# A change to a kernel

A Trainium2 kernel in raw Bass. Each change is traced through the code before it is run; then its result is given, and at the end why.

## The inputs

From the reference program:

~~~python
kernel_name = 'mk_pixart_seq_d4_seqx_r4_4a2764'
~~~

The reference program's inputs, by name, type and shape:

~~~text
x: float32 [2, 1024, 256]
cond_1024: float32 [2, 256]
ctx_1024: float32 [2, 77, 256]
mask_BxS2_bf1: bool [2, 77]
mask_SxS_bk0: bool [1024, 1024]
L0_xcond_adaLN_W: float32 [256, 2304]
L0_xcond_adaLN_b: float32 [2304]
L0_xcond_norm1_w: float32 [256]
L0_xcond_qkv_W: float32 [256, 768]
L0_xcond_attn_out_W: float32 [256, 256]
L0_xcond_normc_w: float32 [256]
L0_xcond_cq_W: float32 [256, 256]
L0_xcond_ck_W: float32 [256, 256]
L0_xcond_cv_W: float32 [256, 256]
L0_xcond_co_W: float32 [256, 256]
L0_xcond_norm2_w: float32 [256]
L0_xcond_mlp_W1: float32 [256, 1024]
L0_xcond_mlp_b1: float32 [1024]
L0_xcond_mlp_W2: float32 [1024, 256]
L0_xcond_mlp_b2: float32 [256]
L1_xcond_W_mod: float32 [256, 1536]
L1_xcond_b_mod: float32 [1536]
L1_xcond_W_qkv: float32 [256, 768]
L1_xcond_b_qkv: float32 [768]
L1_xcond_W_proj: float32 [256, 256]
L1_xcond_b_proj: float32 [256]
L1_xcond_W_qc: float32 [256, 256]
L1_xcond_b_qc: float32 [256]
L1_xcond_W_kvc: float32 [256, 512]
L1_xcond_b_kvc: float32 [512]
L1_xcond_W_cproj: float32 [256, 256]
L1_xcond_b_cproj: float32 [256]
L1_xcond_W_mlp1: float32 [256, 1024]
L1_xcond_b_mlp1: float32 [1024]
L1_xcond_W_mlp2: float32 [1024, 256]
L1_xcond_b_mlp2: float32 [256]
L2_xcond_w_ada: float32 [256, 2304]
L2_xcond_b_ada: float32 [2304]
L2_xcond_w_qkv: float32 [256, 768]
L2_xcond_b_qkv: float32 [768]
L2_xcond_w_so: float32 [256, 256]
L2_xcond_b_so: float32 [256]
L2_xcond_w_q: float32 [256, 256]
L2_xcond_b_q: float32 [256]
L2_xcond_w_kv: float32 [256, 512]
L2_xcond_b_kv: float32 [512]
L2_xcond_w_co: float32 [256, 256]
L2_xcond_b_co: float32 [256]
L2_xcond_w_m1: float32 [256, 2048]
L2_xcond_b_m1: float32 [2048]
L2_xcond_w_m2: float32 [1024, 256]
L2_xcond_b_m2: float32 [256]
L3_xcond_ln1_w: float32 [512, 256]
L3_xcond_ln1_b: float32 [512]
L3_xcond_ln2_w: float32 [512, 256]
L3_xcond_ln2_b: float32 [512]
L3_xcond_ln3_w: float32 [512, 256]
L3_xcond_ln3_b: float32 [512]
L3_xcond_qkv_w: float32 [768, 256]
L3_xcond_sa_out_w: float32 [256, 256]
L3_xcond_q_w: float32 [256, 256]
L3_xcond_k_w: float32 [256, 256]
L3_xcond_v_w: float32 [256, 256]
L3_xcond_ca_out_w: float32 [256, 256]
L3_xcond_ffn_w1: float32 [1024, 256]
L3_xcond_ffn_b1: float32 [1024]
L3_xcond_ffn_w2: float32 [256, 1024]
L3_xcond_ffn_b2: float32 [256]
~~~

## The kernel

This version passes the check below. Parts that the changes do not touch are left out, as marked.

~~~python
from contextlib import ExitStack
import numpy as np
import concourse.bass as bass
from concourse import mybir
BATCH, TOKENS, FEAT = 2, 1024, 256
HEADS, HEAD = 16, 16
CTX = 77
HIDDEN = 1024
TOPK = 16
WINDOW, SHIFT = 128, 64
P = 128
KF = FEAT // P
TILES = TOKENS // P
GROUP = 4
GROUPS = HEADS // GROUP
BLOCK = 512
BLOCKS = TOKENS // BLOCK
PARTS = 6 * HEAD
ROWS = PARTS + 3
PART_OF = {"q": (0, 0, 0, 1, 1, 2), "k": (0, 1, 2, 0, 1, 0)}
VCOLS = 2 * HEAD
A_SLOTS, B_SLOTS, RING = 2, 3, 3
LEAD = 10
NEG = -float(2.0 ** 100)
GONE = -3.0e38
LAYERS = [
# ... lines 27 to 35 left out
NORMS = [(l, i) for l, cfg in enumerate(LAYERS) for i in range(3) if cfg["norms"][i] is not None]
NCOLS = len(NORMS) * 2 * KF
class Step(dict):
    def __getattr__(self, name):
        return self[name]
    def __setattr__(self, name, value):
        self[name] = value
def plan():
# ... lines 44 to 52 left out
    filled = [0] * RING
    def take(kind, n=1):
        count[kind] += n
        return count[kind] - n
    def add(kind, **kw):
        s = Step(kind=kind, **kw)
        steps.append(s)
        return s
    def norm_steps(l, i, b):
        n = take("stats")
        add("stats", l=l, i=i, b=b, stats=n, xadd=added[b])
        for blk in range(BLOCKS):
            s = add("norm", l=l, i=i, b=b, blk=blk, b0=take("b", KF), xn=take("xn"), stats=n)
            turned.append(s.b0 + KF)
            s.xn_b = turned[-3] if len(turned) > 2 else 0
        return s.b0 + KF - 1
    def project(l, which, b, hh, blk, ht, rope, whiches_cross):
        s = add("project", l=l, which=which, b=b, hh=hh, blk=blk, ht=ht, bn=take("b"), rope=rope,
                split=take("split"), width=BLOCK, cross=whiches_cross,
                before=projected[which] // BLOCKS)
        projected[which] += 1
        return s
    def rotate(s):
        if s.rope:
            s.an = take("a")
            add("rotate", of=s)
        add("split", of=s)
        if s.blk == BLOCKS - 1:
            buf = s.which
            take(buf)
            add("scratch", of=s)
    def attention(l, cross, ht):
        cfg = LAYERS[l]
        kind = "cross" if cross else cfg["kind"]
        select = cross and cfg["kind"] == "window"
        direct = kind != "full"
        whiches = ("q",) if cross else ("q", "k")
# ... lines 90 to 98 left out
        def projection_items(b, hh):
            return [("project", b, hh, w, blk) for w in whiches for blk in range(BLOCKS)]
# ... lines 101 to 127 left out
        def do_first():
# ... lines 129 to 144 left out
            if item[0] == "load":
# ... lines 146 to 148 left out
                filled[g.slot] += len(whiches)
# ... lines 150 to 164 left out
        def run_first(units, until=None):
            nonlocal pos
            done = 0
            while pos < len(first):
                if until is not None:
                    if until in emitted:
                        return
                elif done >= units:
                    if first[pos][0] not in ("max", "project", "flush"):
                        return
                done += do_first()
# ... lines 176 to 185 left out
        def tick():
            for item in list(late):
                item[0] -= 1
                if item[0] <= 0:
                    late.remove(item)
                    item[1]()
# ... lines 192 to 205 left out
        def turn_topk():
            nonlocal pending
            k = unturned.pop(0)
            k.bn = take("b", 2)
            add("topk_turn", of=k)
            if k.t == TILES // BLOCKS // 2 - 1:
                k.of.last_b = count["b"] - 1
                pending = k.of
                emit_pv()
                if k.of.qh == BLOCKS - 1:
                    end_of(k.g)
        unturned = []
        units = []
        def end_of(g):
            g.ost_last = count["ost"] - 1
            g.pv_last = count["pv"] - 1
            if g.g % 2 == 1:
                out_of(g)
        def out_of(g):
            s = add("dense", l=l, b=g.b, hh=g.g // 2, n=take("od"), ost=g.ost_last, akind=kind)
            late.append([1, lambda: add("reciprocal", of=s)])
            late.append([3 if kind == "full" else 2, lambda: add("normalise", of=s)])
            if g.g == GROUPS - 1:
                def out():
                    for u in range(TILES // 2):
                        add("out", l=l, cross=cross, b=g.b, u=u, an=take("a"), od=count["od"], xadd=take("xadd"),
                            gate=gates_seen)
                        added[g.b] = count["xadd"]
                late.append([6 if kind == "full" else 3, out])
# ... lines 235 to 298 left out
        for hh in range(KF):
# ... lines 300 to 317 left out
        def down(h):
            for u in range(BLOCK // P // 2):
                add("down", l=l, b=h.b, blk=h.blk, u=u, an=take("a"), xadd=take("xadd"), par=h.par,
                    hid_b=h.hid_b, hid_a=h.hid_a, gate=gates_seen)
                added[h.b] = count["xadd"]
            if l == len(LAYERS) - 1:
                add("store", b=h.b, blk=h.blk, xadd=count["xadd"])
# ... lines 325 to 337 left out
def blocks_kernel(nc, ins, out):
    f32, bf16, u8 = mybir.dt.float32, mybir.dt.bfloat16, mybir.dt.uint8
    ALU, ACT, AX = mybir.AluOpType, mybir.ActivationFunctionType, mybir.AxisListType
    steps, total = plan()
    ctx = ExitStack()
    with ctx:
        def sb(name, shape, dt=f32):
            return ctx.enter_context(nc.sbuf_tensor(name, shape, dt))
        def sem(name):
            return ctx.enter_context(nc.semaphore(name))
        X = sb("x_tok", [P, BATCH * TILES, FEAT])
        HT = sb("h_feat", [P, KF, BATCH, TOKENS])
        RINGS = sb("rings", [P, 2, RING * GROUP * TOKENS // 2])
        Q6 = RINGS[:, 0, :].bitcast(bf16).rearrange("p (s h t) -> p s h t", s=RING, h=GROUP)
        K6 = RINGS[:, 1, :].bitcast(bf16).rearrange("p (s h t) -> p s h t", s=RING, h=GROUP)
        KC = RINGS[:, 1, :].bitcast(bf16).rearrange("p (s t) -> p s t", s=RING)[:, :, 0:HEADS * 80]\
            .rearrange("p s (h t) -> p s h t", t=80)
        WORK = sb("work", [P, 5120])
        RAW = WORK[:, 0:1024].rearrange("p (s t) -> p s t", s=2)
        ROT = WORK[:, 1024:1536]
        CTN = WORK[:, 1536:1536 + KF * BATCH * CTX].rearrange("p (k t) -> p k t", k=KF)
        SPLIT = {w: WORK[:, o:o + 1536].bitcast(bf16).rearrange("p (j t) -> p j t", j=3)
                 for w, o in (("q", 2048), ("k", 3584))}
        HID = [RINGS[:, 0, 0:4096].rearrange("p (j t) -> p j t", j=HIDDEN // P),
               WORK[:, 0:4096].rearrange("p (j t) -> p j t", j=HIDDEN // P)]
        VA = sb("v_and_ones", [P, TILES, HEADS, VCOLS])
        PT = sb("probs", [P, 2, GROUP, BLOCK])
        XN = PT[:, 0, :, :].rearrange("p (s c) t -> p s (c t)", s=2).rearrange("p s (c t) -> p s c t", t=FEAT)
        OST = sb("out_stage", [P, 2, BLOCK])
        DEN = sb("denominators", [P, TOKENS])
        GW = DEN[:, 0:KF * FEAT].rearrange("p (k f) -> p k f", k=KF)
        WR = sb("w_mlp", [P, 8192])
        MASKT = WR[:, 0:4096].bitcast(bf16).rearrange("p (t q) -> p t q", t=TILES)
        MASKQ = WR[:, 4096:8192].bitcast(bf16).rearrange("p (t q) -> p t q", t=TILES)
        W2 = WR[:, 4096:6144].rearrange("p (k f) -> p k f", k=HIDDEN // P)
        ROPE_L3 = WR[:, 6144:8192].rearrange("p (c t) -> p c t", c=2)
        NSC = 2 * GROUP * CTX
        TS = WR[:, 6144:6144 + 2 * NSC].rearrange("p (s i k) -> p s i k", s=2, k=CTX)
        EX = RINGS[:, 1, 4096:4096 + 3 * NSC].rearrange("p (s i k) -> p s i k", s=3, k=CTX)
        EW = WR[:, 0:3072].rearrange("p (s k) -> p s k", s=3)
        S3 = RINGS[:, 1, 4096:4096 + 2 * NSC].rearrange("p (s i k) -> p s i k", s=2, k=CTX)
        EP = [m.rearrange("p (i k) -> p i k", k=CTX) for m in
              (WR[:, 6144 + 2 * NSC:6144 + 3 * NSC], RINGS[:, 1, 4096 + 2 * NSC:4096 + 3 * NSC])]
        WQKV = sb("w_qkv", [P, KF, 3 * FEAT])
        WO = sb("w_out", [P, KF, FEAT])
        WCQ = sb("w_cross_q", [P, KF, FEAT])
        WCKV = sb("w_cross_kv", [P, KF, 2 * FEAT])
        MISC = sb("rope0_or_context", [P, 1024])
        ROPE_L0 = MISC[:, :].rearrange("p (c t) -> p c t", c=2)
        CTOK = MISC[0:CTX, 0:512].rearrange("p (b f) -> p b f", b=BATCH)
        CNRM = MISC[0:CTX, 512:1024].rearrange("p (b f) -> p b f", b=BATCH)
        GB = sb("gates", [P, BATCH, 2, FEAT])
        TMP = sb("branch_out", [P, 2, FEAT])
        BB = sb("row_biases", [P, 3, FEAT])
        CTXT = sb("ctx_feat", [P, KF, BATCH * CTX])
        IDF = sb("ident_f", [P, P])
        IDB = sb("ident_b", [P, P], bf16)
        ROTM = sb("rot_matrix", [P, P])
        COND = sb("cond", [P, 2, KF, BATCH])
        MODC = sb("mod_cols", [P, NCOLS, BATCH])
        MODB = sb("mod_bias_and_weight", [P, 2, NCOLS])
        COLS = sb("bias_cols", [P, 4, 24])
        STAT = sb("bn_stats", [P, TILES, 6])
        MV = sb("mean_var", [P, BATCH, TILES, 2])
        RSTD = sb("rstd", [P, BATCH, TILES])
        NM = sb("row_max", [P, 2, GROUP * TILES])
        NT = sb("neg_max", [GROUP * TILES, 2, P])
        MS = sb("neg_max_parts", [GROUP * TILES, 2, 3, P], bf16)
        JUNK = sb("masked_scores", [P, TOKENS], bf16)
        M8 = WORK[:, 1848:1976].rearrange("p (s i k) -> p s i k", s=2, k=8)
        M8B = WORK[:, 1976:2040].rearrange("p (i k) -> p i k", k=8)
        MROW = WORK[0:1, 1848:1848 + CTX].bitcast(bf16).rearrange("p (b t) -> p b t", b=BATCH)
        MCOL = sb("kv_mask_col", [CTX, BATCH])
        ONE = WORK[0:1, 1928:1928 + P // 2].bitcast(bf16)
        PA = ctx.enter_context(nc.psum_tensor("ring_a", [P, A_SLOTS, 1024], f32))
        PB = ctx.enter_context(nc.psum_tensor("ring_b", [P, B_SLOTS, BLOCK], f32))
        PC = ctx.enter_context(nc.psum_tensor("ring_c", [P, BLOCK], f32))
        QK_SCR = {w: nc.dram_tensor(f"scr_{w}", [BATCH, HEADS, 6, HEAD, TOKENS], bf16, kind="Internal").ap()
                  for w in "qk"}
        KC_SCR = nc.dram_tensor("scr_ctx_k", [HEADS, 6, HEAD, BATCH * CTX], bf16, kind="Internal").ap()
        MX_SCR = nc.dram_tensor("scr_max", [2, 3, GROUP * TILES, P], bf16, kind="Internal").ap()
        R_SCR = nc.dram_tensor("scr_recip", [2, 8, TOKENS], f32, kind="Internal").ap()
        O_SCR = nc.dram_tensor("scr_out", [BATCH, HEADS, VCOLS, TOKENS], f32, kind="Internal").ap()
        a_full, a_evac = sem("ring_a_filled"), sem("ring_a_evacuated")
# ... lines 422 to 425 left out
        cond_ready, mod_ready, setup_dve = sem("cond_silu"), sem("mod_cols_ready"), sem("dve_setup_done")
        k_ones, mask_ready = sem("k_ones_ready"), sem("mask_bias_ready")
        w_in = {n: sem("in_" + n) for n in ("qkv", "o", "cq", "ckv", "w1", "w2", "gate", "rows", "misc", "rope3")}
        stats_ready, rstd_ready, xn_ready, xn_used = sem("stats_ready"), sem("roots_ready"), sem("xn_ready"), sem("xn_used")
        split_done = sem("split_done")
        scr_in = {w: sem("scratch_written_" + w) for w in "qk"}
        kc_in = sem("context_keys_in")
        ring_in = [sem(f"ring_loaded_{i}") for i in range(RING)]
        max_split, mx_out = sem("max_parts_ready"), sem("max_parts_out")
        max_in = [sem(f"max_rows_in_{i}") for i in range(RING)]
# ... lines 436 to 442 left out
        def bcast(ap, n):
            return ap.unsqueeze(1).broadcast_to([ap.shape[0], n, ap.shape[-1]])
        def w1_view(l):
            n = 2 * HIDDEN if LAYERS[l]["act"] == "swiglu" else HIDDEN
            return WR[:, 0:KF * n].rearrange("p (k f) -> p k f", k=KF)
        def mod_col(l, i, s, kf):
            return (NORMS.index((l, i)) * 2 + s) * KF + kf
        rope_of = {0: ROPE_L0, 3: ROPE_L3}
        def rope_cols(s, c):
            t = rope_of[s.l][:, c, :]
            if s.which == "ck":
                return bcast(t[:, 0:CTX], BATCH)
            at = (s.blk * BLOCK) % s.rope
            return t[:, at:at + BLOCK]
        def tok_view(ap, s):
            return ap[:, 0:s.width].rearrange("p (b t) -> p b t", b=BATCH) if s.which == "ck" else ap[:, 0:s.width]
        def keys_of(g):
            return CTX if g.cross else P
        block = ctx.enter_context(nc.Block())
        @block.sync
        def _(sp):
            def weight(name, dst, src):
                sp.dma_start(dst, src).then_inc(w_in[name], 16)
            def kp(w):
                return w.rearrange("(k p) f -> p k f", p=P)
            def row(v):
                return v.rearrange("(o f) -> o f", o=1).broadcast_to([P, v.shape[0]])
# ... lines 470 to 476 left out
            MODW = RINGS[:, :, :].rearrange("p a t -> p (a t)")[:, 0:KF * NCOLS // KF * FEAT]\
# ... lines 478 to 495 left out
            for s in steps:
# ... lines 497 to 519 left out
                elif s.kind == "scratch":
                    s = s.of
                    sp.wait_ge(split_done, s.split + 1)
                    for j, part in enumerate(PART_OF[s.which]):
                        sp.dma_start(QK_SCR[s.which][s.b, s.hh * 8:s.hh * 8 + 8, j], SPLIT[s.which][:, part, :])\
                            .then_inc(scr_in[s.which], 16)
                elif s.kind == "ctx_scratch":
                    s = s.of
                    sp.wait_ge(split_done, s.split + 1)
                    for j, part in enumerate(PART_OF["k"]):
                        sp.dma_start(KC_SCR[s.hh * 8:s.hh * 8 + 8, j], SPLIT["k"][:, part, 0:BATCH * CTX])\
                            .then_inc(scr_in["k"], 16)
                elif s.kind == "ctx_load":
                    sp.wait_ge(scr_in["k"], 96 * s.written)
                    sp.wait_ge(pv_done, s.pv)
                    for b in range(BATCH):
                        sp.dma_start(KC[0:PARTS, b, :, 0:CTX],
                                     KC_SCR[:, :, :, b * CTX:(b + 1) * CTX].rearrange("h j d t -> (j d) h t"))\
                            .then_inc(kc_in, 16)
                elif s.kind == "load":
                    g = s.g
                    if g.before is not None:
                        sp.wait_ge(pv_done, g.before.pv_last + 1)
                    for w, ring in (("q", Q6), ("k", K6)):
                        if w in g.written:
                            sp.wait_ge(scr_in[w], 96 * g.written[w])
                            sp.dma_start(ring[0:PARTS, g.slot], QK_SCR[w][g.b, g.g * GROUP:(g.g + 1) * GROUP]
                                         .rearrange("h j d t -> (j d) h t")).then_inc(ring_in[g.slot], 16)
# ... lines 548 to 588 left out
        def _(pe):
            def need_a(n):
                if n >= A_SLOTS:
                    pe.wait_ge(a_evac, n - A_SLOTS + 1)
                return PA[:, n % A_SLOTS, :]
            def need_b(n):
                if n >= B_SLOTS:
                    pe.wait_ge(b_evac, n - B_SLOTS + 1)
                return PB[:, n % B_SLOTS, :]
            mm = nc.tensor.matmul
            MODW = RINGS[:, :, :].rearrange("p a t -> p (a t)")[:, 0:KF * NCOLS // KF * FEAT]\
                .rearrange("p (k e f) -> p k e f", k=KF, e=NCOLS // KF)
            pe.wait_ge(cond_ready, 1)
            pe.wait_ge(modw_in, 16 * 2 * len(NORMS))
# ... lines 603 to 612 left out
            for s in steps:
# ... lines 614 to 680 left out
                elif s.kind in ("first", "topk"):
                    g = s.g
                    pe.wait_ge(ring_in[g.slot], 16 * g.filled)
                    if g.cross:
                        pe.wait_ge(kc_in, 32 * (g.l + 1))
                    ps = need_a(s.an)
                    if g.akind == "full":
                        h, t = s.u // TILES, s.u % TILES
                        for half in range(2):
                            last = mm(ps[:, half * BLOCK:(half + 1) * BLOCK], Q6[0:PARTS, g.slot, h, t * P:(t + 1) * P],
                                      K6[0:PARTS, g.slot, h, half * BLOCK:(half + 1) * BLOCK], start=True, stop=True)
                    elif g.akind == "window":
                        for i in range(8):
                            h, w = 2 * s.t + i // 4, s.qh * BLOCK + i % 4 * P
                            last = mm(ps[:, i * P:(i + 1) * P], Q6[0:PARTS, g.slot, h, w:w + P],
                                      K6[0:PARTS, g.slot, h, w:w + P], start=True, stop=True)
                    else:
# ... lines 698 to 700 left out
                        for t in range(2):
                            for h in range(GROUP):
                                at = t * BLOCK + h * P
                                tok = (pair * 2 + t) * P
                                masked = LAYERS[g.l]["mask"]
                                if masked:
                                    mm(ps[:, at:at + CTX], ONE[0:1, :], MROW[0:1, g.b, :], start=True, stop=False)
                                last = mm(ps[:, at:at + CTX], Q6[0:PARTS, g.slot, h, tok:tok + P],
                                          KC[0:PARTS, g.b, g.g * GROUP + h, 0:CTX], start=not masked, stop=True)
                    last.then_inc(a_full, 1)
                elif s.kind == "max":
                    pe.wait_ge(a_evac, s.g.last_a + 1)
                    nc.tensor.transpose(need_b(s.g.max_b)[0:GROUP * TILES, 0:P], NM[:, s.m % 2, :], IDF[:])\
                        .then_inc(b_full, 1)
                elif s.kind == "scores":
                    s, h0, bn = s.of, s.h0, s.bn
                    g = s.g
                    pe.wait_ge(max_in[g.slot], 16 * g.max_filled)
                    pe.wait_ge(k_ones, g.l + 1)
                    if LAYERS[g.l]["mask"]:
                        pe.wait_ge(mask_ready, 4)
                    q0 = s.qh * BLOCK
                    for h in (h0, h0 + 1):
# ... lines 724 to 727 left out
                        last = mm(ps[:, :], K6[0:ROWS, g.slot, h, s.kt * P:(s.kt + 1) * P],
                                  Q6[0:ROWS, g.slot, h, q0:q0 + BLOCK], start=not masked, stop=True)
                        last.then_inc(b_full, 1)
                elif s.kind == "topk_turn":
                    k = s.of
                    pe.wait_ge(tk_exp, k.n + 1)
                    for t in range(2):
                        ps = need_b(k.bn + t)
                        for i in range(4):
# ... lines 737 to 739 left out
                            else:
                                e = EP[k.sel % 2] if k.g.select else EX[:, k.n % 3]
                                last = nc.tensor.transpose(ps[0:CTX, i * P:(i + 1) * P], e[:, t * GROUP + i, :], IDF[:])
                        last.then_inc(b_full, 1)
                elif s.kind == "pv":
                    s = s.of
                    g, n = s.g, keys_of(s.g)
                    pe.wait_ge(b_evac, s.last_b + 1)
                    pe.wait_ge(a_evac, s.v_a + 1)
                    if s.kt == 0 and s.cn:
                        pe.wait_ge(c_evac, s.cn)
                    for h in range(GROUP):
                        o = PC[VCOLS * h:VCOLS * (h + 1), :]
# ... lines 753 to 794 left out
        def _(act):
            def from_b(n):
                act.wait_ge(b_full, n + 1)
                return PB[:, n % B_SLOTS, :]
# ... lines 799 to 802 left out
            for s in steps:
# ... lines 804 to 825 left out
                elif s.kind == "project":
# ... lines 827 to 833 left out
                    if not s.rope:
                        buf = s.which[-1]
                        if s.before:
                            act.wait_ge(scr_in[buf], 96 * s.before)
                        f(SPLIT[buf][:, 0, s.blk * BLOCK:s.blk * BLOCK + s.width], ps[:, 0:s.width], ACT.Identity,
                          bias=COLS[:, s.l, col:col + 1], scale=0.25 if s.which == "q" else 1.0).then_inc(b_evac, 1)
                elif s.kind == "max":
                    ps = from_b(s.g.max_b)
# ... lines 842 to 881 left out
        def _(dve):
            chain = [0]
            def link(ins_):
                chain[0] += 1
                ins_.then_inc(dve_step, 1)
                dve.wait_ge(dve_step, chain[0])
            def from_a(n):
                dve.wait_ge(a_full, n + 1)
                return PA[:, n % A_SLOTS, :]
            v = nc.vector
            def variance(var, eps):
                v.tensor_scalar(var, var, eps, None, ALU.add).then_inc(stats_ready, 1)
            def rstd(y, var, t, n):
                dve.wait_ge(rstd_ready, n + 1)
                link(v.reciprocal(y, y))
                link(v.tensor_tensor(t, y, y, ALU.mult))
                link(v.tensor_tensor(t, t, var, ALU.mult))
                link(v.tensor_scalar(t, t, -0.5, 1.5, ALU.mult, ALU.add))
                link(v.tensor_tensor(y, y, t, ALU.mult))
            v.memset(VA[:], 1.0).then_inc(setup_dve, 1)
            v.memset(ONE, 1.0).then_inc(setup_dve, 1)
            dve.wait_ge(consts_in, 16 * 7)
            link(v.tensor_copy(IDB[:], IDF[:]))
            link(v.tensor_scalar(COLS[:, :, 0:2], COLS[:, :, 0:2], 0.25, None, ALU.mult))
# ... lines 906 to 919 left out
            for s in steps:
# ... lines 921 to 964 left out
                elif s.kind == "split":
# ... lines 966 to 968 left out
                    parts = SPLIT[buf][:, :, s.blk * BLOCK:s.blk * BLOCK + s.width]
                    dve.wait_ge(b_evac, s.bn + 1)
                    if s.before:
                        dve.wait_ge(scr_in[buf], 96 * s.before)
                    if s.rope:
                        if s.l == 3:
                            dve.wait_ge(w_in["rope3"], 16)
                        ps = from_a(s.an)
                        v.tensor_tensor(tok_view(ROT, s), tok_view(ps, s), rope_cols(s, 1), ALU.mult).then_inc(a_evac, 1)
                        rv = tok_view(RAW[:, s.split % 2, :], s)
                        link(v.tensor_tensor(rv, rv, rope_cols(s, 0), ALU.mult))
                        dve.wait_ge(a_evac, s.an + 1)
                        link(v.tensor_tensor(r, r, ROT[:, 0:s.width], ALU.add))
                        link(v.tensor_copy(parts[:, 0, :], r))
                    link(v.tensor_tensor(r, r, parts[:, 0, :], ALU.subtract))
                    link(v.tensor_copy(parts[:, 1, :], r))
                    v.tensor_tensor(parts[:, 2, :], r, parts[:, 1, :], ALU.subtract).then_inc(split_done, 1)
# ... lines 986 to 997 left out
                elif s.kind == "first":
                    g = s.g
                    ps = from_a(s.an)
                    if g.akind == "full" and LAYERS[g.l]["mask"]:
                        dve.wait_ge(mask_ready, 4)
                        h, t = s.u // TILES, s.u % TILES
                        dve.wait_ge(a_evac, s.an)
                        v.tensor_tensor_reduce(out=JUNK[:], in0=ps, in1=MASKQ[:, t, :], scale=1.0, scalar=-3.4e38,
                                               op0=ALU.add, op1=ALU.max, accum_out=NM[:, g.m % 2, s.u:s.u + 1])\
                            .then_inc(a_evac, 1)
                    else:
                        v.tensor_reduce(NM[:, g.m % 2, s.u:s.u + 1], ps, AX.X, ALU.max).then_inc(a_evac, 1)
# ... lines 1010 to 1069 left out
        def _(pool):
            chain = [0]
            def link(ins_):
                chain[0] += 1
                ins_.then_inc(pool_step, 1)
                pool.wait_ge(pool_step, chain[0])
            g_ = nc.gpsimd
            pool.wait_ge(mask_in, 64)
            raw = PT[:, :, :, :].rearrange("p s h t -> p (s h t)")
            for n, (dst, src) in enumerate(((MASKT, raw[:, 0:2048].bitcast(u8).rearrange("p (t q) -> p t q", t=TILES)),
                             (MASKQ, raw[:, 2048:4096].bitcast(u8).rearrange("p (t q) -> p t q", t=TILES)),
                             (MROW.rearrange("p b t -> p (b t)"), JUNK[0:1, 0:BATCH * CTX // 2].bitcast(u8)),
                             (MCOL[:], JUNK[0:CTX, 512:512 + BATCH // 2].bitcast(u8)))):
                (g_.tensor_scalar(dst, src, -1.0, -NEG, ALU.add, ALU.mult)
                 .then_inc(mask_ready, 1))
                pool.wait_ge(mask_ready, n + 1)
            pool.wait_ge(a_evac, 1)
            g_.memset(K6[PARTS:P, :, :, :], 1.0).then_inc(k_ones, 1)
            pool.wait_ge(k_ones, 1)
            for s in steps:
                if s.kind == "gate":
                    if s.l < 3 and s.i == 2:
                        pool.wait_ge(x_add, s.xadd)
                        g_.memset(K6[PARTS:P, 2, :, :], 1.0).then_inc(k_ones, 1)
                        pool.wait_ge(k_ones, s.l + 2)
                elif s.kind == "max":
                    p2 = s.m % 2
                    pool.wait_ge(b_evac, s.g.max_b + 1)
                    r, parts = NT[:, p2, :], MS[:, p2]
                    link(g_.tensor_copy(parts[:, 0, :], r))
                    link(g_.tensor_tensor(out=r, in0=r, in1=parts[:, 0, :], op=ALU.subtract))
                    link(g_.tensor_copy(parts[:, 1, :], r))
                    g_.tensor_tensor(out=parts[:, 2, :], in0=r, in1=parts[:, 1, :], op=ALU.subtract)\
                        .then_inc(max_split, 1)
                    pool.wait_ge(max_split, s.m + 1)
                    pool.dma_start(MX_SCR[p2].rearrange("j r t -> r j t"), MS[:, p2]).then_inc(mx_out, 16)
                    pool.wait_ge(mx_out, 16 * (s.m + 1))
                    pool.dma_start(Q6[PARTS:ROWS, s.g.slot].rearrange("p h t -> p (h t)"),
                                   MX_SCR[p2].rearrange("j r t -> j (r t)")).then_inc(max_in[s.g.slot], 16)
                elif s.kind == "topk" and s.g.select:
                    p2 = s.sel % 2
                    pool.wait_ge(tk_sel, s.sel + 1)
                    link(g_.tensor_scalar(S3[:, p2], S3[:, p2], GONE * 0.9, -1.0e30, ALU.is_gt, ALU.mult))
                    if s.reuse is not None:
# ... lines 1114 to 1128 left out
def kernel(**inputs):
# ... lines 1130 to 1134 left out
    def cols(v):
        return v.reshape(-1, P).T
    def rope_table(n, repeat):
        inv = 1.0 / 10000.0 ** (np.arange(0, HEAD, 2, dtype=f32) / f32(HEAD))
        ang = np.outer(np.concatenate([inv, inv]), np.arange(n, dtype=f32)).astype(f32)
        sign = np.concatenate([-np.ones(HEAD // 2), np.ones(HEAD // 2)])[:, None]
        return np.stack([np.tile(np.cos(ang), (8, 1)), np.tile(np.sin(ang) * sign, (8, 1))], 1).astype(f32)
# ... lines 1142 to 1144 left out
    L = {l: (lambda n, l=l: a[f"L{l}_xcond_{n}"]) for l in range(4)}
# ... lines 1146 to 1204 left out
    for name, v in d.items():
        v = np.ascontiguousarray(v)
        arrays["in_" + name] = v
        aps[name] = nc.dram_tensor("in_" + name, v.shape, mybir.dt.from_np(v.dtype), kind="ExternalInput").ap()
    out = nc.dram_tensor("out_x", (BATCH, TOKENS, FEAT), mybir.dt.float32, kind="ExternalOutput").ap()
# ... lines 1210 to 1213 left out
~~~

## The check

Each version is built for the chip and then run in the instruction-level simulator with its race detector on. The run must end, and the outputs must be finite and agree with the reference within bounds. A version can fail by a data race, a semaphore race, a deadlock, NaN or inf, wrong values, a read of memory that it has not written, or a refusal by the build. The simulator fills memory that was never written with NaN and refuses most reads of bytes that still belong to an earlier tile.

## Change 1, to the kernel above

~~~diff
--- before.py
+++ after.py
@@ -15,10 +15,15 @@
 GROUPS = HEADS // GROUP
 BLOCK = 512
 BLOCKS = TOKENS // BLOCK
-PARTS = 6 * HEAD
-ROWS = PARTS + 3
-PART_OF = {"q": (0, 0, 0, 1, 1, 2), "k": (0, 1, 2, 0, 1, 0)}
+SIDES = 2
+SIDE = P // SIDES
+PAIRS = GROUP // SIDES
+PARTS = 3 * HEAD
+ROWS = PARTS + 2
+PART_OF = {"q": (0, 0, 1), "k": (0, 1, 0)}
 VCOLS = 2 * HEAD
+VUSED = HEAD + 4
+CKEYS = 80
 A_SLOTS, B_SLOTS, RING = 2, 3, 3
 LEAD = 10
 NEG = -float(2.0 ** 100)
@@ -40,6 +45,8 @@
         return self[name]
     def __setattr__(self, name, value):
         self[name] = value
+def first_unit(u):
+    return u // (SIDES * TILES), u % SIDES, u % (SIDES * TILES) // SIDES
 def plan():
     steps = []
     count = dict(m=0, a=1, b=0, c=0, split=0, pv=0, xn=0, xadd=0, group=0, q=0, k=0, od=0, gate=0,
@@ -146,7 +153,7 @@
                 g = item[1]
                 g.written = {w: count[w] for w in whiches}
                 g.before = all_groups[g.n - RING] if g.n >= RING else None
-                filled[g.slot] += len(whiches)
+                filled[g.slot] += SIDES * len(whiches)
                 g.filled = filled[g.slot]
                 add("load", g=g)
                 return 0
@@ -336,7 +343,7 @@
         down(pend)
     return steps, count
 def blocks_kernel(nc, ins, out):
-    f32, bf16, u8 = mybir.dt.float32, mybir.dt.bfloat16, mybir.dt.uint8
+    f32, f32r, bf16, u8 = mybir.dt.float32, mybir.dt.float32r, mybir.dt.bfloat16, mybir.dt.uint8
     ALU, ACT, AX = mybir.AluOpType, mybir.ActivationFunctionType, mybir.AxisListType
     steps, total = plan()
     ctx = ExitStack()
@@ -347,20 +354,20 @@
             return ctx.enter_context(nc.semaphore(name))
         X = sb("x_tok", [P, BATCH * TILES, FEAT])
         HT = sb("h_feat", [P, KF, BATCH, TOKENS])
-        RINGS = sb("rings", [P, 2, RING * GROUP * TOKENS // 2])
-        Q6 = RINGS[:, 0, :].bitcast(bf16).rearrange("p (s h t) -> p s h t", s=RING, h=GROUP)
-        K6 = RINGS[:, 1, :].bitcast(bf16).rearrange("p (s h t) -> p s h t", s=RING, h=GROUP)
-        KC = RINGS[:, 1, :].bitcast(bf16).rearrange("p (s t) -> p s t", s=RING)[:, :, 0:HEADS * 80]\
-            .rearrange("p s (h t) -> p s h t", t=80)
-        WORK = sb("work", [P, 5120])
+        slots_at = nc.sbuf_base
+        RINGS = sb("rings", [P, 2, RING * PAIRS * TOKENS])
+        QK = nc.alloc_sbuf_tensor_at("score_operands", [P, 2, RING, PAIRS * TOKENS], f32r, offset=slots_at)
+        QS, KS = (QK[:, w].rearrange("p s (h t) -> p s h t", h=PAIRS) for w in range(2))
+        KC = QK[:, 1, :, 0:HEADS // SIDES * CKEYS].rearrange("p s (h t) -> p s h t", t=CKEYS)
+        WORK = sb("work", [P, 6144])
         RAW = WORK[:, 0:1024].rearrange("p (s t) -> p s t", s=2)
         ROT = WORK[:, 1024:1536]
         CTN = WORK[:, 1536:1536 + KF * BATCH * CTX].rearrange("p (k t) -> p k t", k=KF)
-        SPLIT = {w: WORK[:, o:o + 1536].bitcast(bf16).rearrange("p (j t) -> p j t", j=3)
-                 for w, o in (("q", 2048), ("k", 3584))}
+        SPLIT = {w: WORK[:, o:o + 2048].bitcast(f32r).rearrange("p (j t) -> p j t", j=2)
+                 for w, o in (("q", 2048), ("k", 4096))}
         HID = [RINGS[:, 0, 0:4096].rearrange("p (j t) -> p j t", j=HIDDEN // P),
                WORK[:, 0:4096].rearrange("p (j t) -> p j t", j=HIDDEN // P)]
-        VA = sb("v_and_ones", [P, TILES, HEADS, VCOLS])
+        VA = sb("v_and_ones", [P, TILES, HEADS, VUSED])
         PT = sb("probs", [P, 2, GROUP, BLOCK])
         XN = PT[:, 0, :, :].rearrange("p (s c) t -> p s (c t)", s=2).rearrange("p s (c t) -> p s c t", t=FEAT)
         OST = sb("out_stage", [P, 2, BLOCK])
@@ -402,20 +409,20 @@
         RSTD = sb("rstd", [P, BATCH, TILES])
         NM = sb("row_max", [P, 2, GROUP * TILES])
         NT = sb("neg_max", [GROUP * TILES, 2, P])
-        MS = sb("neg_max_parts", [GROUP * TILES, 2, 3, P], bf16)
+        MS = sb("neg_max_parts", [GROUP * TILES, 2, 2, P], f32r)
         JUNK = sb("masked_scores", [P, TOKENS], bf16)
         M8 = WORK[:, 1848:1976].rearrange("p (s i k) -> p s i k", s=2, k=8)
         M8B = WORK[:, 1976:2040].rearrange("p (i k) -> p i k", k=8)
-        MROW = WORK[0:1, 1848:1848 + CTX].bitcast(bf16).rearrange("p (b t) -> p b t", b=BATCH)
+        MROW = WORK[0:1, 1848:1848 + CKEYS].bitcast(bf16).rearrange("p (b t) -> p b t", b=BATCH)
         MCOL = sb("kv_mask_col", [CTX, BATCH])
         ONE = WORK[0:1, 1928:1928 + P // 2].bitcast(bf16)
         PA = ctx.enter_context(nc.psum_tensor("ring_a", [P, A_SLOTS, 1024], f32))
         PB = ctx.enter_context(nc.psum_tensor("ring_b", [P, B_SLOTS, BLOCK], f32))
         PC = ctx.enter_context(nc.psum_tensor("ring_c", [P, BLOCK], f32))
-        QK_SCR = {w: nc.dram_tensor(f"scr_{w}", [BATCH, HEADS, 6, HEAD, TOKENS], bf16, kind="Internal").ap()
+        QK_SCR = {w: nc.dram_tensor(f"scr_{w}", [BATCH, HEADS, 3, HEAD, TOKENS], f32, kind="Internal").ap()
                   for w in "qk"}
-        KC_SCR = nc.dram_tensor("scr_ctx_k", [HEADS, 6, HEAD, BATCH * CTX], bf16, kind="Internal").ap()
-        MX_SCR = nc.dram_tensor("scr_max", [2, 3, GROUP * TILES, P], bf16, kind="Internal").ap()
+        KC_SCR = nc.dram_tensor("scr_ctx_k", [HEADS, 3, HEAD, BATCH * CTX], f32, kind="Internal").ap()
+        MX_SCR = nc.dram_tensor("scr_max", [2, 2, GROUP * TILES, P], f32, kind="Internal").ap()
         R_SCR = nc.dram_tensor("scr_recip", [2, 8, TOKENS], f32, kind="Internal").ap()
         O_SCR = nc.dram_tensor("scr_out", [BATCH, HEADS, VCOLS, TOKENS], f32, kind="Internal").ap()
         a_full, a_evac = sem("ring_a_filled"), sem("ring_a_evacuated")
@@ -456,6 +463,8 @@
             return t[:, at:at + BLOCK]
         def tok_view(ap, s):
             return ap[:, 0:s.width].rearrange("p (b t) -> p b t", b=BATCH) if s.which == "ck" else ap[:, 0:s.width]
+        def rows_of(side, n):
+            return slice(SIDE * side, SIDE * side + n)
         def keys_of(g):
             return CTX if g.cross else P
         block = ctx.enter_context(nc.Block())
@@ -521,30 +530,35 @@
                     s = s.of
                     sp.wait_ge(split_done, s.split + 1)
                     for j, part in enumerate(PART_OF[s.which]):
-                        sp.dma_start(QK_SCR[s.which][s.b, s.hh * 8:s.hh * 8 + 8, j], SPLIT[s.which][:, part, :])\
+                        sp.dma_start(QK_SCR[s.which][s.b, s.hh * 8:s.hh * 8 + 8, j], SPLIT[s.which][:, part, :].bitcast(f32))\
                             .then_inc(scr_in[s.which], 16)
                 elif s.kind == "ctx_scratch":
                     s = s.of
                     sp.wait_ge(split_done, s.split + 1)
                     for j, part in enumerate(PART_OF["k"]):
-                        sp.dma_start(KC_SCR[s.hh * 8:s.hh * 8 + 8, j], SPLIT["k"][:, part, 0:BATCH * CTX])\
+                        sp.dma_start(KC_SCR[s.hh * 8:s.hh * 8 + 8, j], SPLIT["k"][:, part, 0:BATCH * CTX].bitcast(f32))\
                             .then_inc(scr_in["k"], 16)
                 elif s.kind == "ctx_load":
-                    sp.wait_ge(scr_in["k"], 96 * s.written)
+                    sp.wait_ge(scr_in["k"], 48 * s.written)
                     sp.wait_ge(pv_done, s.pv)
                     for b in range(BATCH):
-                        sp.dma_start(KC[0:PARTS, b, :, 0:CTX],
-                                     KC_SCR[:, :, :, b * CTX:(b + 1) * CTX].rearrange("h j d t -> (j d) h t"))\
-                            .then_inc(kc_in, 16)
+                        for side in range(SIDES):
+                            sp.dma_start(KC[rows_of(side, PARTS), b, :, 0:CTX].bitcast(f32),
+                                         KC_SCR[side::SIDES, :, :, b * CTX:(b + 1) * CTX]
+                                         .rearrange("h j d t -> (j d) h t")).then_inc(kc_in, 16)
                 elif s.kind == "load":
                     g = s.g
                     if g.before is not None:
                         sp.wait_ge(pv_done, g.before.pv_last + 1)
-                    for w, ring in (("q", Q6), ("k", K6)):
+                    if not g.cross:
+                        sp.wait_ge(k_ones, g.l + 1)
+                    for w, ring in (("q", QS), ("k", KS)):
                         if w in g.written:
-                            sp.wait_ge(scr_in[w], 96 * g.written[w])
-                            sp.dma_start(ring[0:PARTS, g.slot], QK_SCR[w][g.b, g.g * GROUP:(g.g + 1) * GROUP]
-                                         .rearrange("h j d t -> (j d) h t")).then_inc(ring_in[g.slot], 16)
+                            sp.wait_ge(scr_in[w], 48 * g.written[w])
+                            for side in range(SIDES):
+                                sp.dma_start(ring[rows_of(side, PARTS), g.slot].bitcast(f32),
+                                             QK_SCR[w][g.b, g.g * GROUP + side:(g.g + 1) * GROUP:SIDES]
+                                             .rearrange("h j d t -> (j d) h t")).then_inc(ring_in[g.slot], 16)
                 elif s.kind == "out_stage":
                     s = s.of
                     sp.wait_ge(c_evac, s.cn + 1)
@@ -599,6 +613,7 @@
             MODW = RINGS[:, :, :].rearrange("p a t -> p (a t)")[:, 0:KF * NCOLS // KF * FEAT]\
                 .rearrange("p (k e f) -> p k e f", k=KF, e=NCOLS // KF)
             pe.wait_ge(cond_ready, 1)
+            mm(PC[:, :], IDF[:], MISC[:, 0:BLOCK], start=True, stop=True)
             pe.wait_ge(modw_in, 16 * 2 * len(NORMS))
             ps = PA[:, 0, :].rearrange("p (c b) -> p c b", b=BATCH)
             for e, (l, i) in enumerate(NORMS):
@@ -682,31 +697,33 @@
                     g = s.g
                     pe.wait_ge(ring_in[g.slot], 16 * g.filled)
                     if g.cross:
-                        pe.wait_ge(kc_in, 32 * (g.l + 1))
+                        pe.wait_ge(kc_in, 16 * SIDES * BATCH * (g.l + 1))
                     ps = need_a(s.an)
                     if g.akind == "full":
-                        h, t = s.u // TILES, s.u % TILES
+                        pair, side, t = first_unit(s.u)
+                        rows = rows_of(side, PARTS)
                         for half in range(2):
-                            last = mm(ps[:, half * BLOCK:(half + 1) * BLOCK], Q6[0:PARTS, g.slot, h, t * P:(t + 1) * P],
-                                      K6[0:PARTS, g.slot, h, half * BLOCK:(half + 1) * BLOCK], start=True, stop=True)
+                            last = mm(ps[:, half * BLOCK:(half + 1) * BLOCK], QS[rows, g.slot, pair, t * P:(t + 1) * P],
+                                      KS[rows, g.slot, pair, half * BLOCK:(half + 1) * BLOCK], start=True, stop=True)
                     elif g.akind == "window":
                         for i in range(8):
-                            h, w = 2 * s.t + i // 4, s.qh * BLOCK + i % 4 * P
-                            last = mm(ps[:, i * P:(i + 1) * P], Q6[0:PARTS, g.slot, h, w:w + P],
-                                      K6[0:PARTS, g.slot, h, w:w + P], start=True, stop=True)
+                            side, w = i % SIDES, s.qh * BLOCK + i // SIDES * P
+                            at, rows = side * BLOCK + i // SIDES * P, rows_of(side, PARTS)
+                            last = mm(ps[:, at:at + P], QS[rows, g.slot, s.t, w:w + P],
+                                      KS[rows, g.slot, s.t, w:w + P], start=True, stop=True)
                     else:
                         pair = s.qh * 2 + s.t
                         if g.l == 0:
                             pe.wait_ge(mask_ready, 4)
-                        for t in range(2):
-                            for h in range(GROUP):
-                                at = t * BLOCK + h * P
-                                tok = (pair * 2 + t) * P
-                                masked = LAYERS[g.l]["mask"]
-                                if masked:
-                                    mm(ps[:, at:at + CTX], ONE[0:1, :], MROW[0:1, g.b, :], start=True, stop=False)
-                                last = mm(ps[:, at:at + CTX], Q6[0:PARTS, g.slot, h, tok:tok + P],
-                                          KC[0:PARTS, g.b, g.g * GROUP + h, 0:CTX], start=not masked, stop=True)
+                        masked = LAYERS[g.l]["mask"]
+                        for i in range(2 * GROUP):
+                            side, hp, t = i % SIDES, i // SIDES % PAIRS, i // GROUP
+                            at, rows = side * BLOCK + i // SIDES * P, rows_of(side, PARTS)
+                            tok = (pair * 2 + t) * P
+                            if masked:
+                                mm(ps[:, at:at + CTX + 1], ONE[0:1, :], MROW[0:1, g.b, 0:CTX + 1], start=True, stop=False)
+                            last = mm(ps[:, at:at + CTX + 1], QS[rows, g.slot, hp, tok:tok + P],
+                                      KC[rows, g.b, g.g * PAIRS + hp, 0:CTX + 1], start=not masked, stop=True)
                     last.then_inc(a_full, 1)
                 elif s.kind == "max":
                     pe.wait_ge(a_evac, s.g.last_a + 1)
@@ -715,7 +732,7 @@
                 elif s.kind == "scores":
                     s, h0, bn = s.of, s.h0, s.bn
                     g = s.g
-                    pe.wait_ge(max_in[g.slot], 16 * g.max_filled)
+                    pe.wait_ge(max_in[g.slot], 16 * SIDES * g.max_filled)
                     pe.wait_ge(k_ones, g.l + 1)
                     if LAYERS[g.l]["mask"]:
                         pe.wait_ge(mask_ready, 4)
@@ -725,8 +742,9 @@
                         masked = LAYERS[g.l]["mask"]
                         if masked:
                             mm(ps[:, :], IDB[:], MASKT[:, s.kt, q0:q0 + BLOCK], start=True, stop=False)
-                        last = mm(ps[:, :], K6[0:ROWS, g.slot, h, s.kt * P:(s.kt + 1) * P],
-                                  Q6[0:ROWS, g.slot, h, q0:q0 + BLOCK], start=not masked, stop=True)
+                        rows = rows_of(h % SIDES, ROWS)
+                        last = mm(ps[:, :], KS[rows, g.slot, h // SIDES, s.kt * P:(s.kt + 1) * P],
+                                  QS[rows, g.slot, h // SIDES, q0:q0 + BLOCK], start=not masked, stop=True)
                         last.then_inc(b_full, 1)
                 elif s.kind == "topk_turn":
                     k = s.of
@@ -739,7 +757,8 @@
                                                            EW[:, k.n % 3, (t * 4 + i) * P:(t * 4 + i + 1) * P], IDF[:])
                             else:
                                 e = EP[k.sel % 2] if k.g.select else EX[:, k.n % 3]
-                                last = nc.tensor.transpose(ps[0:CTX, i * P:(i + 1) * P], e[:, t * GROUP + i, :], IDF[:])
+                                e_at = i % SIDES * GROUP + t * PAIRS + i // SIDES
+                                last = nc.tensor.transpose(ps[0:CTX, i * P:(i + 1) * P], e[:, e_at, :], IDF[:])
                         last.then_inc(b_full, 1)
                 elif s.kind == "pv":
                     s = s.of
@@ -749,7 +768,7 @@
                     if s.kt == 0 and s.cn:
                         pe.wait_ge(c_evac, s.cn)
                     for h in range(GROUP):
-                        o = PC[VCOLS * h:VCOLS * (h + 1), :]
+                        o = PC[VCOLS * h:VCOLS * h + VUSED, :]
                         head = g.g * GROUP + h
                         if g.akind == "window":
                             for i in range(BLOCK // WINDOW):
@@ -834,7 +853,7 @@
                     if not s.rope:
                         buf = s.which[-1]
                         if s.before:
-                            act.wait_ge(scr_in[buf], 96 * s.before)
+                            act.wait_ge(scr_in[buf], 48 * s.before)
                         f(SPLIT[buf][:, 0, s.blk * BLOCK:s.blk * BLOCK + s.width], ps[:, 0:s.width], ACT.Identity,
                           bias=COLS[:, s.l, col:col + 1], scale=0.25 if s.which == "q" else 1.0).then_inc(b_evac, 1)
                 elif s.kind == "max":
@@ -899,6 +918,7 @@
                 link(v.tensor_scalar(t, t, -0.5, 1.5, ALU.mult, ALU.add))
                 link(v.tensor_tensor(y, y, t, ALU.mult))
             v.memset(VA[:], 1.0).then_inc(setup_dve, 1)
+            v.memset(WORK[0:1, 1848:1848 + CKEYS], 0.0).then_inc(setup_dve, 1)
             v.memset(ONE, 1.0).then_inc(setup_dve, 1)
             dve.wait_ge(consts_in, 16 * 7)
             link(v.tensor_copy(IDB[:], IDF[:]))
@@ -969,7 +989,7 @@
                     parts = SPLIT[buf][:, :, s.blk * BLOCK:s.blk * BLOCK + s.width]
                     dve.wait_ge(b_evac, s.bn + 1)
                     if s.before:
-                        dve.wait_ge(scr_in[buf], 96 * s.before)
+                        dve.wait_ge(scr_in[buf], 48 * s.before)
                     if s.rope:
                         if s.l == 3:
                             dve.wait_ge(w_in["rope3"], 16)
@@ -980,9 +1000,7 @@
                         dve.wait_ge(a_evac, s.an + 1)
                         link(v.tensor_tensor(r, r, ROT[:, 0:s.width], ALU.add))
                         link(v.tensor_copy(parts[:, 0, :], r))
-                    link(v.tensor_tensor(r, r, parts[:, 0, :], ALU.subtract))
-                    link(v.tensor_copy(parts[:, 1, :], r))
-                    v.tensor_tensor(parts[:, 2, :], r, parts[:, 1, :], ALU.subtract).then_inc(split_done, 1)
+                    v.tensor_tensor(parts[:, 1, :], r, parts[:, 0, :], ALU.subtract).then_inc(split_done, 1)
                 elif s.kind in ("v", "ctx_v"):
                     ps = from_a(s.an)
                     i = int(s.kind == "ctx_v")
@@ -998,15 +1016,16 @@
                 elif s.kind == "first":
                     g = s.g
                     ps = from_a(s.an)
+                    pair, side, t = first_unit(s.u)
+                    col = (pair * SIDES + side) * TILES + t
                     if g.akind == "full" and LAYERS[g.l]["mask"]:
                         dve.wait_ge(mask_ready, 4)
-                        h, t = s.u // TILES, s.u % TILES
                         dve.wait_ge(a_evac, s.an)
                         v.tensor_tensor_reduce(out=JUNK[:], in0=ps, in1=MASKQ[:, t, :], scale=1.0, scalar=-3.4e38,
-                                               op0=ALU.add, op1=ALU.max, accum_out=NM[:, g.m % 2, s.u:s.u + 1])\
+                                               op0=ALU.add, op1=ALU.max, accum_out=NM[:, g.m % 2, col:col + 1])\
                             .then_inc(a_evac, 1)
                     else:
-                        v.tensor_reduce(NM[:, g.m % 2, s.u:s.u + 1], ps, AX.X, ALU.max).then_inc(a_evac, 1)
+                        v.tensor_reduce(NM[:, g.m % 2, col:col + 1], ps, AX.X, ALU.max).then_inc(a_evac, 1)
                 elif s.kind == "topk" and not s.g.select:
                     p2 = s.n % 2
                     n = P if s.g.akind == "window" else CTX
@@ -1075,37 +1094,42 @@
                 pool.wait_ge(pool_step, chain[0])
             g_ = nc.gpsimd
             pool.wait_ge(mask_in, 64)
+            pool.wait_ge(setup_dve, 3)
             raw = PT[:, :, :, :].rearrange("p s h t -> p (s h t)")
             for n, (dst, src) in enumerate(((MASKT, raw[:, 0:2048].bitcast(u8).rearrange("p (t q) -> p t q", t=TILES)),
                              (MASKQ, raw[:, 2048:4096].bitcast(u8).rearrange("p (t q) -> p t q", t=TILES)),
-                             (MROW.rearrange("p b t -> p (b t)"), JUNK[0:1, 0:BATCH * CTX // 2].bitcast(u8)),
+                             (MROW[:, :, 0:CTX], JUNK[0:1, 0:BATCH * CTX // 2].bitcast(u8)
+                              .rearrange("p (b t) -> p b t", b=BATCH)),
                              (MCOL[:], JUNK[0:CTX, 512:512 + BATCH // 2].bitcast(u8)))):
                 (g_.tensor_scalar(dst, src, -1.0, -NEG, ALU.add, ALU.mult)
                  .then_inc(mask_ready, 1))
                 pool.wait_ge(mask_ready, n + 1)
             pool.wait_ge(a_evac, 1)
-            g_.memset(K6[PARTS:P, :, :, :], 1.0).then_inc(k_ones, 1)
+            g_.memset(KS[SIDE // 2:SIDE, :, :, :].bitcast(f32), 1.0)
+            g_.memset(KS[SIDE + SIDE // 2:P, :, :, :].bitcast(f32), 1.0).then_inc(k_ones, 1)
             pool.wait_ge(k_ones, 1)
             for s in steps:
                 if s.kind == "gate":
                     if s.l < 3 and s.i == 2:
                         pool.wait_ge(x_add, s.xadd)
-                        g_.memset(K6[PARTS:P, 2, :, :], 1.0).then_inc(k_ones, 1)
+                        g_.memset(KS[SIDE // 2:SIDE, 2, :, :].bitcast(f32), 1.0)
+                        g_.memset(KS[SIDE + SIDE // 2:P, 2, :, :].bitcast(f32), 1.0).then_inc(k_ones, 1)
                         pool.wait_ge(k_ones, s.l + 2)
                 elif s.kind == "max":
                     p2 = s.m % 2
                     pool.wait_ge(b_evac, s.g.max_b + 1)
                     r, parts = NT[:, p2, :], MS[:, p2]
                     link(g_.tensor_copy(parts[:, 0, :], r))
-                    link(g_.tensor_tensor(out=r, in0=r, in1=parts[:, 0, :], op=ALU.subtract))
-                    link(g_.tensor_copy(parts[:, 1, :], r))
-                    g_.tensor_tensor(out=parts[:, 2, :], in0=r, in1=parts[:, 1, :], op=ALU.subtract)\
+                    g_.tensor_tensor(out=parts[:, 1, :], in0=r, in1=parts[:, 0, :], op=ALU.subtract)\
                         .then_inc(max_split, 1)
                     pool.wait_ge(max_split, s.m + 1)
-                    pool.dma_start(MX_SCR[p2].rearrange("j r t -> r j t"), MS[:, p2]).then_inc(mx_out, 16)
+                    pool.dma_start(MX_SCR[p2].rearrange("j r t -> r j t"), MS[:, p2].bitcast(f32)).then_inc(mx_out, 16)
                     pool.wait_ge(mx_out, 16 * (s.m + 1))
-                    pool.dma_start(Q6[PARTS:ROWS, s.g.slot].rearrange("p h t -> p (h t)"),
-                                   MX_SCR[p2].rearrange("j r t -> j (r t)")).then_inc(max_in[s.g.slot], 16)
+                    for side in range(SIDES):
+                        pool.dma_start(QS[SIDE * side + PARTS:SIDE * side + ROWS, s.g.slot].bitcast(f32)
+                                       .rearrange("p h (t x) -> p h t x", x=P),
+                                       MX_SCR[p2].rearrange("j (h a t) x -> a j h t x", a=SIDES, h=PAIRS)[side])\
+                            .then_inc(max_in[s.g.slot], 16)
                 elif s.kind == "topk" and s.g.select:
                     p2 = s.sel % 2
                     pool.wait_ge(tk_sel, s.sel + 1)
~~~

### Trace

**1. The diff in order.**
- Constants: `PARTS` 96 to 48, `ROWS` 99 to 50, two sides at partitions 0 and 64; `VUSED` 20, `CKEYS` 80, new `first_unit`.
- `filled` grows by 2 per operand.
- `RINGS` gets an f32r alias `QK`; `QS`, `KS`, `KC` views; `WORK` 6144; `SPLIT` two f32r parts; `VA` 20 columns; `MS`, `MROW`; f32 scratch.
- SP: scratch thresholds 48, loads per side, a new `k_ones` wait.
- PE: initial `mm(PC...)`; score loops by side; cross reads 78 columns; new turn index; PV writes 20 rows.
- ACT and DVE: thresholds 48, extra memset, one-residue split, `NM` column.
- Pool: wait on `setup_dve` 3, paired memsets, two-part maxima, two max loads.

**2. Space and alias.** Does anything overrun? `RINGS` is 2*3*2*1024*4 = 49152 B, as before (2*6144*4). `WORK` grows 4096 B, `MS` goes 1536 to 2048, and `VA` shrinks 8*16*12*4 = 6144 B. The net is -1536 B. `slots_at = nc.sbuf_base` is taken immediately before `RINGS`, and `QK` has the same 12288 words. `SPLIT` spans 2048:4096 and 4096:6144, inside `WORK`. `EX` ends at 4096+1848 = 5944, below 6144.

**3. Scratch counts.** Each scratch step issues three DMAs of 16, so 48. Before, six gave 96. `SPLIT[buf]` reuse waits `48 * s.before`, and loads wait `48 * g.written[w]`. Both are complete counts of what SP had issued. One load adds 2 DMAs per operand, 64 for q and k; `filled` adds 4 and PE waits `16 * g.filled` = 64. Cross adds 2, giving 32. `kc_in` gets 2 batches * 2 sides * 16 = 64, and the wait is 16*2*2*(l+1). `max_in` gets 32 per group, and `16 * SIDES * g.max_filled` agrees.

**4. Head mapping.** Group 1, side 1 loads scratch heads 5 and 7 (`4+1:8:2`). Scores for h=3 read side 1, pair 1, which is head 7. For KC, `side::SIDES` with index `g.g * PAIRS + hp` = 3 gives head 7 too. The shapes are [48, 2, 1024] and [48, 8, 77] on both ends. Part products are (0,0), (0,1), (1,0), all but the small residue squared.

**5. Maxima.** `first_unit`: u=0 is (0,0,0), u=1 (0,1,0), u=17 (1,1,0), u=31 (1,1,7). The column is (pair*2+side)*8+t: 0, 8, 24, 31, a bijection onto head*8+t. The rearrange `(h a t)` has h=2, a=2, t=8, so it picks the right rows. The destination rows 48:50 and 112:114, viewed [2,2,8,128], match. K rows 48, 49, 112, 113 must be one.

**6. Ones against key loads.** The memset now covers rows 32:64 and 96:128 while loads write 0:48 and 64:112. Can a load be overwritten? `sp.wait_ge(k_ones, g.l + 1)` orders noncross loads behind it; ctx_load follows such loads on SP. Counts: initially 1, then l+2 at the gate of layer l, which layer l+1 requires. The gate waits for `x_add` of the older layer, so no wait cycle appears.
Only the second memset increments. Is the first complete by then? The Trainium skill's GPSIMD page has each core finish its share of N before N+1, and an instruction completes when all eight cores report. The second's completion therefore covers the first. Starts 32 and 96 with 32 partitions are plain.

**7. Column 77 of KC.** DMA writes 0:77, while PE reads `0:CTX + 1`. Is column 77 written? KC slots 0 and 1 alias key slots fully loaded in rows 0:48 and 64:112 (2048 columns) by layer 0 self attention, and that load was awaited through `ring_in`. The column holds finite stale keys. The turn reads `e[:, e_at, :]`, 77 wide; the selection code that consumes the PSUM is left out. A later key load is held as the rest of KC is. MROW column 77 is zeroed by the WORK memset 1848:1928, and ONE starts at 1928. Pool waits `setup_dve` 3, so its MROW write follows, and `mask_ready` 4 carries ONE to PE.

**8. Row tiles and banks.** Side 0 and side 1 sit in different row groups, and the PSUM page warns against different row tiles in one bank at once. Full first: one unit uses one side over both banks, and `need_a` waits on `a_evac` before an A slot is used again. Window: `at = side * BLOCK + ...` gives bank 0 to side 0, bank 1 to side 1. Scores: heads h0, h0+1 take different B slots. These close.
Masked cross: for i=1 the `ONE[0:1]` matmul starts at row 0 and writes bank 1, and the KC matmul at rows 64:112 follows into bank 1. These are different row positions in one bank. Their row counts, 1 and 48, suggest different tile sizes; the measured collision is for tiles "of one tiling mode". The Trainium skill does not say what happens across modes. This stays a residual risk. Masked scores begin with 128 row `IDB`, which occupies every row group.
Accumulation: each mask start is followed at once by its start=False partner in the same bank before another start there, so bits stay right.

**9. Order of score tiles.** Window index is side*4+w with head 2*s.t+side, identical to the old (i//4)*4+i%4. Cross index is side*4+t*2+hp. In the turn, i=3, t=1: `e_at` = 4+2+1 = 7; the first pass at i=7 has side 1, hp 1, t 1 and at = 512+3*128, block 7. i=1, t=0 gives 4 and pass i=1 gives block 4. The selecting steps act per block, with details left out, but the permutation is the same for each group.

**10. PC and the initial matmul.** PV writes 20 of each 32 rows; the evacuation may copy all. `mm(PC[:, :], IDF[:], MISC[:, 0:BLOCK])` fills every row with one bank of 512. Are IDF and MISC loaded? PE has only `cond_ready`. Its producer and the constant loads are left out. `w_in["misc"]` exists, but the DVE rope code waits only for `rope3` in layer 3, which hints that rope 0 belongs to the seven constants. This is the largest open read. VA's column count 20 covers 16 values plus ones, and the output starts 0, 32, 64, 96 are legal.

**11. Operand types.** Score matmuls take f32r on both sides; mask ones take bf16 on both. Widths 78, 128 and 512 are even. Split writers output into f32r views and residues subtract the rounded part. DMAs bitcast the SBUF end to f32 and the DRAM scratch is f32, so no HWDGE cast arises. Pool touches SBUF only. The memset bitcasts likewise.

**12. Weighing.** No certain fault was found. The riskiest new access is the `MISC` read by the PC matmul, whose ordering rests on unseen constant loads behind `pe.wait_ge(cond_ready, 1)`; the masked side 1 bank comes second. If one fails it is a race or a read of unwritten memory. The key overlap is closed by `sp.wait_ge(k_ones, g.l + 1)`. The forecast is a pass.

Verdict before the run: it passes the check (chance of passing: 70 in 100).

### Result

The version passed the check. It also gave the right result on a Trainium2 chip.

## Why change 1 passed

A near version read memory that it had not written, or went out of bounds:

~~~text
RuntimeError: Attempt to read data for psum tensor ring_c (id: 3) accessed memory that's partially uninitialized
~~~

From that version to this one:

~~~diff
--- before.py
+++ after.py
@@ -414,5 +414,5 @@
         M8 = WORK[:, 1848:1976].rearrange("p (s i k) -> p s i k", s=2, k=8)
         M8B = WORK[:, 1976:2040].rearrange("p (i k) -> p i k", k=8)
-        MROW = WORK[0:1, 1848:1848 + CTX].bitcast(bf16).rearrange("p (b t) -> p b t", b=BATCH)
+        MROW = WORK[0:1, 1848:1848 + CKEYS].bitcast(bf16).rearrange("p (b t) -> p b t", b=BATCH)
         MCOL = sb("kv_mask_col", [CTX, BATCH])
         ONE = WORK[0:1, 1928:1928 + P // 2].bitcast(bf16)
@@ -614,4 +614,5 @@
                 .rearrange("p (k e f) -> p k e f", k=KF, e=NCOLS // KF)
             pe.wait_ge(cond_ready, 1)
+            mm(PC[:, :], IDF[:], MISC[:, 0:BLOCK], start=True, stop=True)
             pe.wait_ge(modw_in, 16 * 2 * len(NORMS))
             ps = PA[:, 0, :].rearrange("p (c b) -> p c b", b=BATCH)
@@ -721,5 +722,5 @@
                             tok = (pair * 2 + t) * P
                             if masked:
-                                mm(ps[:, at:at + CTX], ONE[0:1, :], MROW[0:1, g.b, :], start=True, stop=False)
+                                mm(ps[:, at:at + CTX + 1], ONE[0:1, :], MROW[0:1, g.b, 0:CTX + 1], start=True, stop=False)
                             last = mm(ps[:, at:at + CTX + 1], QS[rows, g.slot, hp, tok:tok + P],
                                       KC[rows, g.b, g.g * PAIRS + hp, 0:CTX + 1], start=not masked, stop=True)
@@ -918,4 +919,5 @@
                 link(v.tensor_tensor(y, y, t, ALU.mult))
             v.memset(VA[:], 1.0).then_inc(setup_dve, 1)
+            v.memset(WORK[0:1, 1848:1848 + CKEYS], 0.0).then_inc(setup_dve, 1)
             v.memset(ONE, 1.0).then_inc(setup_dve, 1)
             dve.wait_ge(consts_in, 16 * 7)
@@ -1093,8 +1095,10 @@
             g_ = nc.gpsimd
             pool.wait_ge(mask_in, 64)
+            pool.wait_ge(setup_dve, 3)
             raw = PT[:, :, :, :].rearrange("p s h t -> p (s h t)")
             for n, (dst, src) in enumerate(((MASKT, raw[:, 0:2048].bitcast(u8).rearrange("p (t q) -> p t q", t=TILES)),
                              (MASKQ, raw[:, 2048:4096].bitcast(u8).rearrange("p (t q) -> p t q", t=TILES)),
-                             (MROW.rearrange("p b t -> p (b t)"), JUNK[0:1, 0:BATCH * CTX // 2].bitcast(u8)),
+                             (MROW[:, :, 0:CTX], JUNK[0:1, 0:BATCH * CTX // 2].bitcast(u8)
+                              .rearrange("p (b t) -> p b t", b=BATCH)),
                              (MCOL[:], JUNK[0:CTX, 512:512 + BATCH // 2].bitcast(u8)))):
                 (g_.tensor_scalar(dst, src, -1.0, -NEG, ALU.add, ALU.mult)
~~~

After the change PV writes only `PC[VCOLS * h:VCOLS * h + VUSED, :]`. That is rows 0:20, 32:52, 64:84 and 96:116, so 80 of 128 partitions of ring_c, and 48 stay untouched by PV. Before, the slices ran to `VCOLS * (h + 1)` and covered all 128.

The line that keeps the narrower write right is `mm(PC[:, :], IDF[:], MISC[:, 0:BLOCK], start=True, stop=True)`. It writes 128 rows by 512 fp32 columns, one whole bank, before the step loop. It stands earlier than every PV in the same TensorE stream, and the PSUM page says matmuls complete in program order. Later PV matmuls replace only their own 20-row bands, and the other 12 rows of each band keep old written values.

The near version lacks that line, and its run stopped with a read of `ring_c` that was "partially uninitialized". The reader is likely the evacuation of PC, whose line is left out and which the message does not name. The rule, that PSUM must be written before it is read, comes from the checker and its message. The near version was not run on a chip.

The trace in hindsight. Step 10 decided it: PV "writes 20 of each 32 rows; the evacuation may copy all", and the new matmul "fills every row". The near version's message confirms that something reads the unwritten part. Step 12 still ranked that line as the riskiest access rather than as the protection.



The result settles the doubt in step 10 for the simulator: the `IDF` and `MISC` reads met neither a race nor NaN. That step rested on unseen loads and on a hint about rope 0. The masked cross case of step 8 drew no error and the chip result was right, though the general rule for row tiles of different sizes stays unstated. Step 7's selection code was also left out.

To carry over. When a matmul's output is narrowed to part of each partition band in PSUM, check whether a later read still spans the full bands, and find an earlier write that covers the rows now skipped.
